# A change to a kernel

A Trainium2 kernel in raw Bass. Each change is traced through the code before it is run; then its result is given, and at the end why.

## The inputs

The reference program's inputs, by name, type and shape:

~~~text
L0_attn_x: float32 [16, 512, 256]
L0_attn_w_q: float32 [16, 256]
L0_attn_b_q: float32 [16]
L0_attn_w_k: float32 [16, 256]
L0_attn_b_k: float32 [16]
L0_ffn_weight: float32 [256, 256]
L1_attn_qkv_w: float32 [256, 768]
L1_attn_c1: float32 []
L1_attn_c2: float32 []
L1_attn_conv1_w: float32 [4, 1, 3]
L1_attn_gn_g: float32 [4]
L1_attn_gn_b: float32 [4]
L1_attn_conv2_w: float32 [1, 4, 3]
L1_attn_conv2_b: float32 [1]
L1_attn_ch_w1: float32 [256, 64]
L1_attn_ch_b1: float32 [64]
L1_attn_ch_w2: float32 [64, 256]
L1_attn_ch_b2: float32 [256]
L1_attn_proj_w: float32 [256, 256]
L1_attn_proj_b: float32 [256]
L1_ffn_shared_w1: float32 [512, 256]
L1_ffn_shared_w2: float32 [256, 512]
L1_ffn_expert_w1: float32 [8, 512, 256]
L1_ffn_expert_w2: float32 [8, 256, 512]
L1_ffn_router_w: float32 [8, 256]
L1_ffn_ln_gamma: float32 [256]
L1_ffn_ln_beta: float32 [256]
~~~

## The kernel

This version passes the check below. Parts that the changes do not touch are left out, as marked.

~~~python
import numpy as np
import concourse.bass as bass
from concourse import mybir
from contextlib import ExitStack
F32 = mybir.dt.float32
F32R = mybir.dt.float32r
F16 = mybir.dt.float16
BF16 = mybir.dt.bfloat16
I32 = mybir.dt.int32
ALU = mybir.AluOpType
ACT = mybir.ActivationFunctionType
AX = mybir.AxisListType
P = 128
B, SEQ, D = 16, 512, 256
TOK = B * SEQ
# ... lines 16 to 27 left out
SLOT = 256
NGT = SLOT // P
NF = TOK // SLOT - NE + 1
NHALF = (TOK + NE * (P - 1)) // P - NF * NGT
NPAIR = -(-NHALF // NGT)
# ... lines 33 to 37 left out
NLATE = NF - NEARLY
assert NEARLY <= -(-(BEARLY * SEQ - NE * (SLOT - 1)) // SLOT)
NG = NF + NPAIR
CAP = TOK + SLOT
ROWS = NE * CAP + SLOT
HREC, RREC = D + 1, D + 1
# ... lines 44 to 46 left out
NGR, NGB, NGS, NGY, NGI = 5, 4, 3, 4, 8
# ... lines 48 to 53 left out
PER = {
# ... lines 55 to 59 left out
    "qks": NT, "chw": 4, "Ml": 1, "x3": NT, "HTl": 2, "Sl": FC, "y": NT, "r": 2, "rg": 1, "rout": 8, "acc": 2, "rank": 1, "place": 3, "hid": 1,
        "gTr": 1, "gT": 1, "gTl": 1, "gnb": 1, "gup": FC, "gsilu": FC, "gSh": 1, "gSl": 1, "gdown": NGT, "gy": 1, "gx": 1,
    "gn": NGT,
}
def at(name, b, i=0):
    return PER[name] * b + i + 1
# ... lines 66 to 68 left out
def program(nc, t, ctx):
# ... lines 70 to 92 left out
    before = sb("before", [P, P], BF16)
# ... lines 94 to 97 left out
    mhalf = sb("mhalf", [P, 2 * NT])
# ... lines 99 to 101 left out
    wqk = sb("wqk", [P, DC, P])
    bqk = sb("bqk", [P, 1])
# ... lines 104 to 118 left out
    W0T = sb("W0T", [P, DC, D], F32R)
# ... lines 120 to 130 left out
    e2s = sb("e2s", [P, NE + 1, D])
# ... lines 132 to 153 left out
    bst = ring("bst", 4, [P, NT, 6])
    mv = ring("mv", 4, [P, NT, 2])
    rstd = ring("rstd", 4, [P, NT])
# ... lines 157 to 165 left out
    QS = ring("QS", 2, [P, GC, 6])
# ... lines 167 to 176 left out
    q_exi = sb("q_exi", [P, NF], I32)
    q_offi = sb("q_offi", [P, NF], I32)
    group_w = sb("group_w", [P, NF])
    group_first = sb("group_first", [P, NF])
# ... lines 181 to 214 left out
    S = ring("S", 2, [P, SEQ])
    Sh = sb("Sh", [P, FC, SEQ], F16)
    Sl = sb("Sl", [P, FC, SEQ], F16)
    R = ring("R", 2, [P, NT, RREC])
# ... lines 219 to 264 left out
    G_h = ring("G_h", NGR, [P, NGT, HREC])
    G_r = ring("G_r", NGR, [P, NGT, RREC])
    G_T = ring("G_T", NGB, [P, 2, DC, SLOT], F16)
    G_y = ring("G_y", NGY, [P, NGT, D])
# ... lines 269 to 309 left out
    m_z = sb("m_z", [P, NRUN])
    m_end = sb("m_end", [P, NRUN])
    m_rs = sb("m_rs", [P, NRUN + 1])
    m_d = sb("m_d", [P, NRUN])
    m_dd = sb("m_dd", [P, NRUN])
    m_ex = sb("m_ex", [P, NPAIR * NGT])
    m_e8 = sb("m_e8", [P, NPAIR * NGT])
    m_e16 = sb("m_e16", [P, NPAIR * NGT])
# ... lines 318 to 326 stand in the diff
    xv = t["x"].rearrange("(b j p) d -> b p j d", j=NT, p=P)
    xTv = t["xT"].rearrange("(c p) (b n) -> b p c n", p=P, n=SEQ)
    small = [
        (pw[:], t["pw"].rearrange("(c p) n -> p c n", p=P)),
        (wvT[:], t["wvT"].rearrange("(c p) n -> p c n", p=P)),
        (cw1[:], t["cw1"].rearrange("(c p) n -> p c n", p=P)),
        (cw2[:], t["cw2"]), (cb1[:], t["cb1"]), (cb2[:], t["cb2"]),
        (pb_row[:], t["pb"].to_broadcast([P, D])), (gam[:], t["gam"].to_broadcast([P, D])), (bet[:], t["bet"].to_broadcast([P, D])),
# ... lines 335 to 341 left out
    first = [(wqk[:], t["wqk"].rearrange("(c p) m -> p c m", p=P), "wqk"), (bqk[:], t["bqk"], "bqk"),
             (w0[:], t["w0"].rearrange("(c p) i -> p c i", p=P), "w0l"),
# ... lines 344 to 350 left out
    def half(w, j):
        return (w - NF) * NGT + j
    def tr_bank(w):
        return banks[0 if w < NSINGLE or w % 2 == 0 else 6]
    def up_bank(w, i):
        return banks[((1, 3), (4, 5))[w % 2][i]]
    def down_bank(w):
        return banks[2 if w < NSINGLE or w % 2 == 0 else 7]
    def before_in_bank(w):
# ... lines 360 to 365 stand in the diff
    h_flat = o_h[:].rearrange("p b c j -> p (b c j)")
    sq_flat = o_sq[:].rearrange("p b c j -> p (b c j)")
    A_flat = o_A[:].rearrange("p b c j -> p (b c j)")
    A_one = o_A[:, :, 0, :]
    NO = 27
    NROW = 4
    def sp_program():
        def load_x(b):
# ... lines 374 to 384 left out
        def load_e1(q):
# ... lines 386 to 388 left out
            if q == 1:
                sp.wait_ge(s["et0"], 1)
            elif q >= 2:
                sp.wait_ge(s["et1"], q)
                sp.wait_ge(s["dgm"], q)
            w = t["sw1"] if e == NE else t["ew1"][e]
            sp.dma_start(e1n[:], w.rearrange("(c p) n -> p c n", p=P)).then_inc(s["e0n"], 16)
        def load_e2(q):
# ... lines 397 to 399 left out
            if q >= 1:
                sp.wait_ge(s["et0"], q + 1)
# ... lines 402 to 416 left out
        def pad_rows():
            sp.wait_ge(s["vset"], 1)
# ... lines 419 to 422 left out
        def maxima(b):
            if not NROW <= b < B:
                return
            with nc.allow_non_contiguous_dma(reason="a column of each tile into one row"):
                for j in range(NT):
                    sp.wait_ge(s["max"], at("max", b, j))
                    sp.dma_start(Qs[96:97, j * P:(j + 1) * P].bitcast(F32), NM[b % 2][:, j:j + 1].bitcast(F32)).then_inc(s["nmd"], 16)
        sp.dma_start(wqk[:], first[0][1]).then_inc(s["wqk"], 16)
# ... lines 431 to 470 left out
        def gload(w):
            if not 0 <= w < NG:
# ... lines 473 to 484 left out
            if w == NF:
                sp.wait_ge(s["hpads"], 16 * NE)
                sp.wait_ge(s["mixed"], NMIX)
            if w >= NGR:
                sp.wait_ge(s["gTr"], at("gTr", w - NGR))
                sp.wait_ge(s["gid"], w - NGR + 1)
            if w < NF:
                o = sp.value_load(q_offi[0:1, w:w + 1], min_val=0, max_val=NE * CAP)
                row_of[w] = o
                sp.dma_start(G_h[w % NGR][:], hrec[bass.DynSlice(o, SLOT), :].rearrange("(p j) c -> p j c", p=P)).then_inc(s[f"gath{w % NGR}"], 16)
            else:
                for j in range(NGT):
                    o = sp.value_load(m_offi[0:1, half(w, j):half(w, j) + 1], min_val=0, max_val=NE * CAP)
                    row_of[w, j] = o
                    sp.dma_start(G_h[w % NGR][:, j, :], hrec[bass.DynSlice(o, P), :]).then_inc(s[f"gath{w % NGR}"], 16)
        def rload(w):
            if not 0 <= w < NG:
# ... lines 502 to 508 left out
            if w == NF:
                sp.wait_ge(s["rpads"], 16 * NE)
            if w >= NGR:
                sp.wait_ge(s["gx"], at("gx", w - NGR))
                sp.wait_ge(s["veg"], w - NGR + 1)
            if w < NF:
                sp.dma_start(G_r[w % NGR][:], rrec[bass.DynSlice(row_of[w], SLOT), :].rearrange("(p j) c -> p j c", p=P)).then_inc(s[f"gatr{w % NGR}"], 16)
            else:
                for j in range(NGT):
                    sp.dma_start(G_r[w % NGR][:, j, :], rrec[bass.DynSlice(row_of[w, j], P), :]).then_inc(s[f"gatr{w % NGR}"], 16)
# ... lines 519 to 527 left out
        for w in range(NEARLY):
            gload(w)
            if w < NGR:
                rload(w)
            elif w > NGR:
                rload(w - 1)
        rload(NEARLY - 1)
        for w in range(NEARLY, NG + 4):
# ... lines 536 to 541 left out
        for w in range(NG - NGY, NG):
            sp.wait_ge(s[f"out{w % NGY}"], 16 * NGT * (w // NGY + 1))
    def pe_program():
        def proj(b):
# ... lines 546 to 550 left out
            for c in range(DC):
                last = pe.matmul(banks[0][:], wqk[:, c, :], XT[:, c, :], start=c == 0, stop=c == DC - 1)
# ... lines 553 to 572 left out
        def scoreT(b, k):
# ... lines 574 to 577 left out
            else:
                pe.wait_ge(s["nmd"], 16 * NT * (b - NROW + 1))
# ... lines 580 to 608 left out
        def ffn(b, i):
            if not 0 <= b < B:
                return
            if b == 0 and i == 0:
                pe.wait_ge(s["W0T"], 1)
# ... lines 614 to 617 left out
            for j in (2 * i, 2 * i + 1):
                out = banks[3][:, j % 2 * D:(j % 2 + 1) * D]
                for c in range(DC):
                    pe.matmul(out, T1h[:, c, j * P:(j + 1) * P], W0T[:, c, :], start=c == 0, stop=False)
                    last = pe.matmul(out, T1l[:, c, j * P:(j + 1) * P], W0T[:, c, :], start=False, stop=c == DC - 1)
# ... lines 623 to 697 left out
        def nb(g):
# ... lines 699 to 701 left out
            if g >= 1:
                pe.wait_ge(s["e2s"], g + 2)
            if g == B // GB - 1:
                pe.wait_ge(s["guard"], 20)
# ... lines 706 to 738 left out
        def hT(b, k):
# ... lines 740 to 742 left out
            if b == 0:
                pe.wait_ge(s["guard"], 10)
# ... lines 745 to 814 left out
        def w0sum():
            pe.wait_ge(s["rest"], 1)
            pe.matmul(banks[2][:, 0:1], ones[:], wsum[:, 0:1], start=True, stop=True).then_inc(s["w0sum"], 1)
        def w0T():
# ... lines 819 to 822 left out
            last.then_inc(s["w0T"], 1)
# ... lines 824 to 834 left out
        def rest_gate():
            pe.wait_ge(s["tiny"], NTINY)
            pe.wait_ge(s["rest"], 9)
            pe.wait_ge(s["W0T"], 1)
            for c in range(DC):
                last = pe.matmul(banks[2][:, 0:NE], betc[:, c:c + 1].to_broadcast([P, P]), rw[:, c, :], start=c == 0, stop=c == DC - 1)
            last.then_inc(s["csum"], 1)
        def map_et0(q):
            if not 0 <= q < NMAP:
                return
            pe.wait_ge(s["m0"], 7 * q + 5)
            if q == 1:
                pe.wait_ge(s["e2s"], 1)
# ... lines 848 to 854 left out
            last.then_inc(s["et0"], 1)
        def map_et1(q):
            if not 0 <= q < NMAP:
                return
            pe.wait_ge(s["m1"], 5 * q + 5)
            if q == 1:
                pe.wait_ge(s["ET1"], 1)
            elif q >= 2:
                pe.wait_ge(s["ET0"], q + 1)
# ... lines 864 to 868 left out
            last.then_inc(s["et1"], 1)
        def map_dg(q):
            if not 0 <= q < NMAP:
                return
            pe.wait_ge(s["m1"], 5 * q + 5)
            if q < 2:
                pe.wait_ge(s["ET0"], q + 1)
            else:
                pe.wait_ge(s["ET1"], q + 1)
            for c in range(DC):
                last = pe.matmul(banks[6 if q < 2 else 2][:, c * P:(c + 1) * P], esc[:, 1, c:c + 1].to_broadcast([P, P]), ident[:], start=True, stop=True)
            last.then_inc(s["dgm"], 1)
# ... lines 881 to 889 left out
        def guard_max(w):
            pe.wait_ge(s["guard"], 10 * w + 1)
            if w == 0:
                pe.wait_ge(s["ET1"], 2)
            else:
                pe.wait_ge(s["e2s"], NMAP)
            pe.transpose(banks[2 if w else 7][0:1, 0:P], smax[:, NE + 1:NE + 2], ident[:]).then_inc(s["smaxT"], 1)
        def guard_bound(w):
            pe.wait_ge(s["guard"], 10 * w + 3)
            if w == 0:
                pe.wait_ge(s["e2s"], 2)
            pe.matmul(banks[2 if w else 6][:, 0:1], ones[0:1, :], tmp2[0:1, 4:5], start=True, stop=True).then_inc(s["sbound"], 1)
        def guard_bias(w):
            pe.wait_ge(s["guard"], 10 * w + 4)
            pe.wait_ge(s["ET0"], NMAP if w else 1)
# ... lines 905 to 912 left out
            last.then_inc(s["bias"], 1)
        pe.wait_ge(s["const"], NCONST)
        pe.wait_ge(s["vset"], 4)
        expert_of = {}
        def gTr(w):
            if not 0 <= w < NG:
                return
            pe.wait_ge(s[f"gath{w % NGR}"], gathered(w))
# ... lines 921 to 924 left out
            for c in range(DC):
                for j in range(NGT):
                    o = c * SLOT + j * P
                    last = pe.transpose(tr_bank(w)[:, o:o + P], G_h[w % NGR][:, j, c * P:(c + 1) * P], ident[:])
            last.then_inc(s["gTr"], 1)
        def gup(w, i):
            if not 0 <= w < NG:
                return
            f0 = 2 * i
            if f0 == 0:
                if w == 0:
                    pe.wait_ge(s["early"], NFIRST)
                    pe.wait_ge(s["guard"], 20)
                if w == NEARLY:
                    pe.wait_ge(s["sort"], NSORT)
                if w == NF:
                    pe.wait_ge(s["mixed"], NMIX)
                if w < NF:
                    expert_of[w, 0] = expert_of[w, 1] = bass.DynSlice(pe.value_load(q_exi[0:1, w:w + 1], min_val=0, max_val=NE - 1), 1)
                else:
                    for h in range(NGT):
                        expert_of[w, h] = bass.DynSlice(pe.value_load(m_exi[0:1, half(w, h):half(w, h) + 1], min_val=0, max_val=NE - 1), 1)
# ... lines 947 to 955 left out
            bk, gt = up_bank(w, i), G_T[w % NGB]
            for ff in (f0, f0 + 1):
                o = (ff - f0) * SLOT
                for a, b, e in [(0, SLOT, expert_of[w, 0])] if w < NF else [(j * P, (j + 1) * P, expert_of[w, j]) for j in range(NGT)]:
# ... lines 960 to 963 left out
        def gdown(w, j):
            if not 0 <= w < NG:
                return
            if j == 0:
                pe.wait_ge(s["gSl"], at("gSl", w))
            if j == 0:
                if before_in_bank(w) >= 0:
                    pe.wait_ge(s["gy"], at("gy", before_in_bank(w)))
                elif w > 0:
                    pe.wait_ge(s["y"], at("y", B - 1, 3))
                else:
                    pe.wait_ge(s["ode"], NO * (B // GB))
            for k, (f, x) in enumerate([(f, x) for f in range(FC) for x in (G_Sh, G_Sl)]):
                last = pe.matmul(down_bank(w)[:, j * D:(j + 1) * D], x[w % NGB][:, f, j * P:(j + 1) * P],
                                 E2T[:, expert_of[w, j], f, :], start=k == 0, stop=k == 2 * FC - 1)
            last.then_inc(s["gdown"], 1)
        proj(0)
        w_row()
        w0sum()
        w_all()
        score(0, 0)
        score(0, 1)
        score(0, 2)
        w0T()
# ... lines 988 to 1399 left out
        gdown(11, 0)
        gdown(11, 1)
# ... lines 1402 to 1404 left out
        gdown(12, 0)
        gdown(12, 1)
# ... lines 1407 to 1410 left out
        gdown(13, 0)
        gdown(13, 1)
        for w in range(WLOOP, NG + 7):
# ... lines 1414 to 1416 left out
            gdown(w - 4, 0)
            gdown(w - 4, 1)
    def act_program():
        def qk(b):
# ... lines 1421 to 1425 left out
            act.activation(Qs[0:64, :], banks[0][0:64, :], ACT.Identity, bias=bqk[0:64, :])
            act.activation(Ks[0:64, :], banks[0][64:128, :], ACT.Identity, bias=bqk[64:128, :])
            act.activation(Qs[64:128, :], banks[0][0:64, :], ACT.Identity, bias=bqk[0:64, :]).then_inc(s["qkhi"], 1)
# ... lines 1429 to 1440 left out
        def x1c(b, j):
            if not 0 <= b < B:
                return
            act.wait_ge(s["mv0"], NT * b + j + 1)
            act.activation(X1[:, j, :], X1[:, j, :], ACT.Identity, bias=mv[0][:, j, 0:1], scale=-1.0).then_inc(s["x1c"], 1)
        def sq2(b, j):
# ... lines 1447 to 1451 left out
            if b >= 2 and j == 0:
                act.wait_ge(s["ve1"], b - 1)
            act.activation(junk2[:, j % 2, :], X2[b % NX2][:, j, :], ACT.Square, scale=D ** -0.5 / T_UP,
                           accum_out=SQ2[b % 2][:, j:j + 1]).then_inc(s["sq2"], 1)
        def x2s(b, j):
            if not 0 <= b < B:
                return
            if j == 0:
                act.wait_ge(s["rs1"], b + 1)
# ... lines 1461 to 1463 left out
        def sq3(b, j):
# ... lines 1465 to 1469 left out
            if b >= 2 and j == 0:
                act.wait_ge(s["ve2"], b - 1)
# ... lines 1472 to 1489 left out
        def gate_r(b):
# ... lines 1491 to 1495 left out
            act.activation(R1[:], banks[4][0:RED, 0:1], ACT.Relu, bias=cb1[:], scale=1.0 / (SEQ * T_UP)).then_inc(s["gate_r"], 1)
# ... lines 1497 to 1535 left out
        def hn(b, j):
            if not 0 <= b < B:
                return
            if j == 0:
                act.wait_ge(s["rs2"], b + 1)
# ... lines 1541 to 1543 left out
                if b < 2:
                    act.wait_ge(s["guard"], 10)
            act.activation(HN[b % 2][:, j, 0:D], X2[b % NX2][:, j, :], ACT.Copy, scale=R3[b % 4][:, 0, j:j + 1]).then_inc(s["hn"], 1)
        def HT_(b, k):
# ... lines 1548 to 1550 left out
            if b == B - 1:
                act.wait_ge(s["guard"], 20)
# ... lines 1553 to 1561 left out
        def silu(b, f):
# ... lines 1563 to 1567 left out
            act.activation(S[f % 2][:], banks[(7, 6)[f % 2]][:], ACT.Silu, bias=e1b[:, NE, f:f + 1],
# ... lines 1569 to 1576 left out
        def map_r0(q):
            if not 0 <= q < NMAP:
                return
            act.wait_ge(s["m0"], 7 * q + 3)
            for c in range(FC):
                last = act.activation(e1n[:, c, :], e1n[:, c, :], ACT.Identity, bias=rne[:, 0:1], scale=esr[:, 0, c:c + 1])
            last.then_inc(s["eround0"], 1)
        def map_r1(q):
            if not 0 <= q < NMAP:
                return
            act.wait_ge(s["m1"], 5 * q + 3)
            w = e2n if q else e2n0
            for c in range(DC):
                last = act.activation(w[:, c, :], w[:, c, :], ACT.Identity, bias=rne[:, 0:1], scale=esr[:, 1, c:c + 1])
            last.then_inc(s["eround1"], 1)
        def map_E0(q):
            if not 0 <= q < NMAP:
                return
            act.wait_ge(s["et0"], q + 1)
            b16 = banks[6 if q < 2 else 2][:].bitcast(F16)
            act.activation(E1T[:, expert(q), :, :], b16.rearrange("p (c m) -> p c m", m=FF), ACT.Copy).then_inc(s["ET0"], 1)
        def map_E1(q):
            if not 0 <= q < NMAP:
                return
            act.wait_ge(s["et1"], q + 1)
            b16 = banks[7 if q < 2 else 2][:].bitcast(F16)
            act.activation(E2T[:, expert(q), :, :], b16.rearrange("p (c m) -> p c m", m=D), ACT.Copy).then_inc(s["ET1"], 1)
        def map_s(q):
            if not 0 <= q < NMAP:
                return
            act.wait_ge(s["dgm"], q + 1)
            act.activation(e2s[:, expert(q), :], banks[6 if q < 2 else 2][:, 0:D], ACT.Copy).then_inc(s["e2s"], 1)
# ... lines 1609 to 1623 left out
        def W0T_():
            act.wait_ge(s["rest"], 8)
            for c in range(DC):
                last = act.activation(W0T[:, c, :], banks[2][:, c * D:(c + 1) * D], ACT.Identity, bias=tmp2[:, c:c + 1])
            last.then_inc(s["W0T"], 1)
        act.dma_start(bqk[:], first[1][1]).then_inc(s["bqk"], 16)
        act.dma_start(w0[:], first[2][1]).then_inc(s["w0l"], 16)
# ... lines 1631 to 1633 left out
        act.wait_ge(s["vset"], 1)
        act.activation(warm[:], warm[:], ACT.Exp)
        act.wait_ge(s["vset"], 4)
        def gT(w):
            if not 0 <= w < NG:
                return
            act.wait_ge(s["gTr"], at("gTr", w))
            if w >= NGB:
                act.wait_ge(s["gup"], at("gup", w - NGB, FC - 1))
            for c in range(DC):
                last = act.activation(G_T[w % NGB][:, 0, c, :], tr_bank(w)[:, c * SLOT:(c + 1) * SLOT], ACT.Copy, scale=gamc[:, c:c + 1])
            last.then_inc(s["gT"], 1)
        expert_of = {}
        def gsilu(w, i):
            if not 0 <= w < NG:
                return
            f0 = 2 * i
            if f0 == 0:
                if w == 0:
                    act.wait_ge(s["early"], NFIRST)
                    act.wait_ge(s["guard"], 20)
                if w == NEARLY:
                    act.wait_ge(s["sort"], NSORT)
                if w == NF:
                    act.wait_ge(s["mixed"], NMIX)
                if w < NF:
                    expert_of[w, 0] = expert_of[w, 1] = bass.DynSlice(act.value_load(q_exi[0:1, w:w + 1], min_val=0, max_val=NE - 1), 1)
                else:
                    for h in range(NGT):
                        expert_of[w, h] = bass.DynSlice(act.value_load(m_exi[0:1, half(w, h):half(w, h) + 1], min_val=0, max_val=NE - 1), 1)
# ... lines 1664 to 1669 left out
            for ff in (f0, f0 + 1):
                o = (ff - f0) * SLOT
                for a, b, e in [(0, SLOT, expert_of[w, 0])] if w < NF else [(j * P, (j + 1) * P, expert_of[w, j]) for j in range(NGT)]:
                    last = act.activation(G_S[w % NGS][:, ff, a:b], bk[:, o + a:o + b], ACT.Silu, bias=e1b[:, e, ff], scale=e1s[:, e, ff])
                last.then_inc(s["gsilu"], 1)
        def gSh(w):
            if not 0 <= w < NG:
                return
            act.wait_ge(s["gsilu"], at("gsilu", w, FC - 1))
            if w >= NGB:
                act.wait_ge(s["gdown"], at("gdown", w - NGB, NGT - 1))
            elif w < NGB - 1:
                act.wait_ge(s["r"], at("r", B - 5 + w, 1))
            else:
                act.wait_ge(s["x3"], at("x3", B - 1, NT - 1))
# ... lines 1685 to 1691 stand in the diff
            act.activation(yj, yj, ACT.Identity, bias=gnb4[w % 4][:, j:j + 1], scale=rstd[w % 4][:, j:j + 1]).then_inc(s["gn"], 1)
        qk(0)
        map_r0(0)
        nmr_(0)
        W0T_()
        exp(0, 0)
        exp(0, 1)
# ... lines 1699 to 2092 left out
    def dve_program():
        def mv_(b, j):
            if not 0 <= b < B:
                return
            dve.wait_ge(s["bn0"], NT * b + j + 1)
            if b >= 1:
                dve.wait_ge(s["ve0"], b)
                dve.wait_ge(s["x1c"], at("x1c", b - 1, j))
            dve.bn_aggr(mv[0][:, j, :], bst[0][:, j, :]).then_inc(s["mv0"], 1)
        def ve0(b):
            if not 0 <= b < B:
                return
            dve.wait_ge(s["mv0"], NT * (b + 1))
            if b >= 1:
                dve.wait_ge(s["ve1"], b)
            dve.tensor_scalar(rstd[0][:], mv[0][:, :, 1], LN_EPS / T_UP ** 2, LN_EPS * LN_EPS / T_UP ** 2, ALU.mult, ALU.add).then_inc(s["ve0"], 1)
        def ve1(b):
# ... lines 2110 to 2112 left out
            dve.wait_ge(s["ve0"], b + 1)
            if b >= 1:
                dve.wait_ge(s["rs1"], b)
            dve.tensor_tensor(rstd[1][:], SQ2[b % 2][:], rstd[0][:], ALU.add).then_inc(s["ve1"], 1)
        def ve2(b):
# ... lines 2118 to 2120 left out
            if b >= 2:
                dve.wait_ge(s["rs2"], b - 1)
            dve.tensor_scalar(V3[b % 2][:, 0], SQ3[b % 2][:], 1.0 + LN_EPS, LN_EPS * LN_EPS * T_UP ** 2, ALU.mult, ALU.add)
            dve.tensor_scalar(V3[b % 2][:, 1], SQ3[b % 2][:], LN_EPS * T_UP ** 2, None, ALU.add).then_inc(s["ve2"], 1)
        def qklo(b):
# ... lines 2126 to 2129 left out
            dve.scalar_tensor_tensor(Ks[64:96, :], banks[0][64:96, :], bqk[64:96, :], Ks[0:32, :].bitcast(F32),
                                     ALU.add, ALU.subtract).then_inc(s["qklo"], 1)
# ... lines 2132 to 2146 left out
        def x1(b, i):
# ... lines 2148 to 2153 left out
            dve.scalar_tensor_tensor(X1[:, i, :], banks[(1, 0)[i % 2]][:, 0:D], RI[b % 2][:, i:i + 1], X[b % 2][:, i, 0:D],
                                     ALU.mult, ALU.subtract).then_inc(s["x1"], 1)
        def bn0(b, j):
# ... lines 2157 to 2159 left out
            if b >= 1:
                dve.wait_ge(s["mv0"], NT * (b - 1) + j + 1)
            dve.bn_stats(bst[0][:, j, :], X1[:, j, :]).then_inc(s["bn0"], 1)
        def T1l_(b, c):
# ... lines 2164 to 2166 left out
            dve.tensor_tensor(T1l[:, c, :], banks[3][:], T1h[:, c, :].bitcast(F32), ALU.subtract).then_inc(s["T1l"], 1)
# ... lines 2168 to 2186 left out
        def TTl_(b, c):
# ... lines 2188 to 2190 left out
            dve.tensor_tensor(TTl[:, c, :], banks[3][:], TTh[:, c, :], ALU.subtract).then_inc(s["TTl"], 1)
        def qks(b, j):
# ... lines 2193 to 2198 left out
            dve.bn_stats(QS[g % 2][:, col, :], banks[(5, 5, 4, 5)[j]][:]).then_inc(s["qks"], 1)
# ... lines 2200 to 2217 left out
        def Ml_(b):
# ... lines 2219 to 2221 left out
            dve.tensor_tensor(Ml[:, :, 0:D], banks[4][:].rearrange("p (m n) -> p m n", m=DC), Mh[:, :, 0:D],
                              ALU.subtract).then_inc(s["Ml"], 1)
# ... lines 2224 to 2233 left out
        def HTl_(b, k):
# ... lines 2235 to 2237 left out
            dve.scalar_tensor_tensor(ht(b)[:, 1, k, :], banks[6 + k][:], gamc[:, k:k + 1], ht(b)[:, 0, k, :], ALU.mult,
                                     ALU.subtract).then_inc(s["HTl"], 1)
# ... lines 2240 to 2272 left out
        def Sl_(b, f):
# ... lines 2274 to 2276 left out
            dve.scalar_tensor_tensor(Sl[:, f, :], S[f % 2][:], sdn[:, 0:1], Sh[:, f, :], ALU.mult, ALU.subtract).then_inc(s["Sl"], 1)
# ... lines 2278 to 2298 left out
        def rg(b):
# ... lines 2300 to 2302 left out
            dve.wait_ge(s["rs2"], b + 1)
# ... lines 2304 to 2308 left out
        def ode(g, k):
            if not 0 <= g < B // GB:
                return
            st = QS[g % 2][:].rearrange("p n (h f) -> p n h f", h=2)
# ... lines 2313 to 2528 left out
        def map0(q, k):
# ... lines 2530 to 2532 left out
            if k == 0:
                if q >= 1:
                    dve.wait_ge(s["m0"], 7 * q)
                dve.wait_ge(s["e0n"], 16 * (q + 1))
                ins = dve.tensor_reduce(sc, e1n[:], AX.X, ALU.add, apply_absolute_value=True)
            elif k == 1:
                dve.wait_ge(s["m0"], 7 * q + 1)
                ins = dve.tensor_scalar(sc, sc, 1.0 / D, 1e-5, ALU.mult, ALU.max)
            elif k == 2:
                dve.wait_ge(s["m0"], 7 * q + 2)
                ins = dve.reciprocal(rs, sc)
            elif k == 3:
                dve.wait_ge(s["eround0"], q + 1)
                ins = dve.tensor_scalar(e1n[:], e1n[:], RNE + 1.0, RNE, ALU.min, ALU.subtract)
            elif k == 4:
                dve.wait_ge(s["m0"], 7 * q + 4)
# ... lines 2549 to 2555 left out
            ins.then_inc(s["m0"], 1)
        def map1(q, k):
# ... lines 2558 to 2561 left out
            if k == 0:
                if q >= 1:
                    dve.wait_ge(s["m1"], 5 * q)
                    dve.wait_ge(s["dgm"], q)
                dve.wait_ge(s["e1n"], 16 * (q + 1))
                ins = dve.tensor_reduce(sc, w[:], AX.X, ALU.add, apply_absolute_value=True)
            elif k == 1:
                dve.wait_ge(s["m1"], 5 * q + 1)
                ins = dve.tensor_scalar(sc, sc, 1.0 / FF, 1e-5, ALU.mult, ALU.max)
            elif k == 2:
                dve.wait_ge(s["m1"], 5 * q + 2)
                ins = dve.reciprocal(rs, sc)
            elif k == 3:
                dve.wait_ge(s["eround1"], q + 1)
                ins = dve.tensor_scalar(w[:], w[:], RNE + 1.0, RNE, ALU.min, ALU.subtract)
            else:
                dve.wait_ge(s["m1"], 5 * q + 4)
                ins = dve.tensor_scalar(wq, w[:], -1.0, None, ALU.max)
            ins.then_inc(s["m1"], 1)
# ... lines 2581 to 2586 left out
        def guard(w, k):
            es = slice(0, NE) if w else slice(NE, NE + 1)
            bk = banks[2 if w else 6]
            if 10 * w + k >= 1:
                dve.wait_ge(s["guard"], 10 * w + k)
            if k == 0:
                dve.wait_ge(s["m0"], 7 * NMAP if w else 7)
                ins = dve.tensor_reduce(smax[:, NE + 1:NE + 2], smax[:, es], AX.X, ALU.max)
            elif k == 1:
                dve.wait_ge(s["smaxT"], w + 1)
# ... lines 2597 to 2599 left out
            elif k == 3:
                dve.wait_ge(s["sbound"], w + 1)
# ... lines 2602 to 2608 left out
            elif k == 7:
                ins = dve.tensor_scalar(e2s[:, es], e2s[:, es], sup[:, w:w + 1], None, ALU.mult)
            elif k == 8:
                dve.wait_ge(s["bias"], w + 1)
# ... lines 2613 to 2616 left out
            ins.then_inc(s["guard"], 1)
# ... lines 2618 to 2660 left out
        def rest(k):
# ... lines 2662 to 2665 left out
            if k == 0:
                dve.wait_ge(s["w0l"], 16)
                ins = dve.tensor_reduce(wsum[:, 0:1], w0[:], AX.XY, ALU.add, apply_absolute_value=True)
            elif k == 1:
                dve.wait_ge(s["w0sum"], 1)
# ... lines 2671 to 2677 left out
            elif k == 5:
                ins = dve.tensor_scalar(w0[:], w0[:], RNE, None, ALU.subtract)
            elif k == 6:
                dve.wait_ge(s["w0T"], 1)
# ... lines 2682 to 2687 left out
            elif k == 9:
                ins = dve.tensor_tensor(q, q, kk, ALU.subtract)
# ... lines 2690 to 2692 left out
            elif k == 11:
                ins = dve.scalar_tensor_tensor(l[:, :, :, 0], both, w_up[:], h[:, :, :, 0], ALU.mult, ALU.subtract)
            elif k == 12:
                ins = dve.tensor_scalar(h[:, :, :, 1], q, w_up[:], None, ALU.mult)
            elif k == 13:
                ins = dve.scalar_tensor_tensor(l[:, :, :, 1], q, w_up[:], h[:, :, :, 1], ALU.mult, ALU.subtract)
# ... lines 2699 to 2703 left out
            elif k in (16, 17):
                if k == 16:
                    dve.wait_ge(s["wsc"], NWSC)
                ins = dve.tensor_scalar(pw[:, k - 16, :], pw[:, k - 16, :], tmp2[:, k - 14:k - 13], m_up[:], ALU.subtract, ALU.mult)
# ... lines 2708 to 2711 left out
            elif k == 20:
                ins = dve.tensor_scalar(pb_row[:], pb_row[:], tmp2[:, 6:7], T_UP, ALU.subtract, ALU.mult)
            elif k == 21:
                dve.wait_ge(s["csum"], 1)
# ... lines 2716 to 2733 left out
            elif k in (33, 35):
                ins = dve.tensor_tensor(rw[:], rw[:], RW3[:, :, (k - 33) // 2, :], ALU.subtract)
# ... lines 2736 to 2757 left out
            elif k == 48:
                ins = dve.tensor_tensor(bet16[:, :, 1], betc[:], bet16[:, :, 0], ALU.subtract)
# ... lines 2760 to 2767 left out
        dve.memset(rpad0[:, D:D + 1], LN_EPS).then_inc(s["vset"], 1)
        dve.memset(Qs[:].bitcast(F32), 0.0)
        dve.memset(Ks[:].bitcast(F32), 0.0).then_inc(s["vset"], 1)
        dve.wait_ge(s["vset"], 2)
# ... lines 2772 to 2774 left out
        dve.wait_ge(s["const"], NCONST)
        dve.tensor_copy(identr[:], ident[:])
        dve.wait_ge(s["wqk"], 16)
        dve.tensor_scalar(wqk[:, :, 0:64], wqk[:, :, 0:64], QK ** -0.5, None, ALU.mult).then_inc(s["vset"], 1)
        dve.wait_ge(s["bqk"], 16)
        dve.tensor_scalar(bqk[0:64, :], bqk[0:64, :], QK ** -0.5, None, ALU.mult).then_inc(s["vset"], 1)
        expert_of = {}
        def gy(w):
            if not 0 <= w < NG:
                return
            if w == 0:
                dve.wait_ge(s["early"], NFIRST)
            if w == NEARLY:
                dve.wait_ge(s["sort"], NSORT)
            if w == NF:
                dve.wait_ge(s["mixed"], NMIX)
            if w < NF:
                expert_of[w, 0] = bass.DynSlice(dve.value_load(q_exi[0:1, w:w + 1], min_val=0, max_val=NE - 1), 1)
# ... lines 2793 to 2798 stand in the diff
            sums = down_bank(w)[:].rearrange("p (j d) -> p j d", j=NGT)
            if w < NF:
                last = dve.tensor_tensor(G_y[w % NGY][:], sums, e2s[:, expert_of[w, 0], :].to_broadcast([P, NGT, D]), ALU.mult)
            else:
                for j in range(NGT):
# ... lines 2804 to 2836 stand in the diff
            dve.wait_ge(s["gT"], at("gT", w))
            for c in range(DC):
                last = dve.scalar_tensor_tensor(G_T[w % NGB][:, 1, c, :], tr_bank(w)[:, c * SLOT:(c + 1) * SLOT], gamc[:, c:c + 1],
                                                G_T[w % NGB][:, 0, c, :], ALU.mult, ALU.subtract)
            last.then_inc(s["gTl"], 1)
        def gSl(w):
            if not 0 <= w < NG:
                return
            dve.wait_ge(s["gSh"], at("gSh", w))
            dve.scalar_tensor_tensor(G_Sl[w % NGB], G_S[w % NGS][:], sdn[:, 1:2], G_Sh[w % NGB], ALU.mult, ALU.subtract).then_inc(s["gSl"], 1)
# ... lines 2847 to 2903 left out
        bn0(0, 0)
# ... lines 2905 to 2911 left out
        bn0(0, 1)
# ... lines 2913 to 2920 left out
        bn0(0, 2)
# ... lines 2922 to 2926 left out
        bn0(0, 3)
# ... lines 2928 to 2957 left out
        ve0(0)
# ... lines 2959 to 2961 left out
        ve1(0)
# ... lines 2963 to 2967 left out
        bn0(1, 0)
# ... lines 2969 to 2972 left out
        bn0(1, 1)
        bn0(1, 2)
# ... lines 2975 to 2984 left out
        bn0(1, 3)
# ... lines 2986 to 2990 left out
        ve0(1)
# ... lines 2992 to 3006 left out
        ve1(1)
        guard(0, 0)
# ... lines 3009 to 3012 left out
        bn0(2, 0)
# ... lines 3014 to 3017 left out
        bn0(2, 1)
        map0(2, 0)
        mv_(2, 1)
        bn0(2, 2)
# ... lines 3022 to 3026 left out
        bn0(2, 3)
# ... lines 3028 to 3030 left out
        guard(0, 1)
        x2p(1)
        T1l_(2, 0)
        guard(0, 2)
# ... lines 3035 to 3039 left out
        guard(0, 3)
# ... lines 3041 to 3047 left out
        guard(0, 4)
# ... lines 3049 to 3056 left out
        guard(0, 5)
# ... lines 3058 to 3065 left out
        ve0(2)
        ve1(2)
# ... lines 3068 to 3071 left out
        guard(0, 6)
        map0(2, 4)
        guard(0, 7)
# ... lines 3075 to 3090 left out
        bn0(3, 0)
        ode(0, 24)
        map0(2, 5)
        bn0(3, 1)
# ... lines 3095 to 3097 left out
        guard(0, 8)
# ... lines 3099 to 3102 left out
        bn0(3, 2)
        guard(0, 9)
# ... lines 3105 to 3113 left out
        bn0(3, 3)
# ... lines 3115 to 3117 left out
        ve2(0)
# ... lines 3119 to 3527 left out
        guard(1, 6)
        TTl_(15, 0)
        place(12, 2)
        guard(1, 7)
# ... lines 3532 to 3535 left out
        guard(1, 8)
# ... lines 3537 to 3545 left out
        guard(1, 9)
# ... lines 3547 to 3609 left out
        ve2(14)
# ... lines 3611 to 3625 left out
        ve2(15)
# ... lines 3627 to 3803 left out
        mix(10)
        for w in range(WLOOP, NG + 7):
            gbn(w - 7, 0)
            gbn(w - 7, 1)
            gmv(w - 7, 0)
            gTl(w - 2)
            gmv(w - 7, 1)
# ... lines 3811 to 3818 stand in the diff
                return
            pool.wait_ge(s["ve1"], b + 1)
            if b >= 2:
                pool.wait_ge(s["x2s"], at("x2s", b - 2, 3))
            pool.tensor_tensor(R2[b % 2][:], rstd[1][:], mhalf[:, 0:NT], ALU.pow).then_inc(s["rs1"], 1)
        def power2(b):
            if not 0 <= b < B:
                return
            pool.wait_ge(s["ve2"], b + 1)
# ... lines 3828 to 3830 left out
            pool.tensor_tensor(R3[b % 4][:].rearrange("p k j -> p (k j)"), V3[b % 2][:].rearrange("p k j -> p (k j)"), mhalf[:],
                               ALU.pow).then_inc(s["rs2"], 1)
        def gnr(g):
# ... lines 3834 to 3836 left out
            pool.tensor_tensor(o_rs[:], o_rs[:], mhalf[:, 0:2 * GB], ALU.pow).then_inc(s["gnr"], 1)
        def hid(b):
# ... lines 3839 to 3842 left out
            else:
                pool.wait_ge(s["guard"], 10)
# ... lines 3845 to 3861 left out
        def step(ins):
            ins.then_inc(s["const"], 1)
            n[0] += 1
            pool.wait_ge(s["const"], n[0])
        n = [0]
        for m, v in ((ident, 0.0), (ident16, 0.0), (identb, 0.0), (maskb, 0.0), (maskbT, 0.0), (ones, 1.0), (onesb, 1.0),
                     (before, 0.0), (from_prev, 0.0), (from_next, 0.0), (edge_prev, 0.0), (edge_next, 0.0),
                     (mhalf, -0.5)):
# ... lines 3870 to 3887 left out
        pool.iota(group_w[:].bitcast(I32), pattern=[[1, NF]], base=0, channel_multiplier=0)
        pool.iota(half_w[:].bitcast(I32), pattern=[[1, NPAIR * NGT]], base=NF * NGT, channel_multiplier=0)
        pool.iota(expert_first[:].bitcast(I32), pattern=[[CAP, NE]], base=0, channel_multiplier=0)
        step(pool.iota(group_first[:].bitcast(I32), pattern=[[SLOT, NF]], base=0, channel_multiplier=0))
# ... lines 3892 to 3894 left out
        step(pool.tensor_copy(group_first[:], group_first[:].bitcast(I32)))
        step(pool.tensor_copy(ebase[:], expert_first[:]))
        assert n[0] == NCONST
        def gid_(w):
            if not 0 <= w < NG:
                return
            pool.wait_ge(s[f"gath{w % NGR}"], gathered(w))
# ... lines 3902 to 3909 stand in the diff
            pool.tensor_tensor(r_, r_, mhalf[:, 0:NGT], ALU.pow).then_inc(s["rsg"], 1)
# ... lines 3911 to 3917 stand in the diff
        power1(0)
        power1(1)
        power1(2)
        gnr(0)
        hid(0)
        power2(0)
        power1(3)
        power2(1)
# ... lines 3926 to 4008 left out
        scatter(0, 0)
        gpower(2)
        scatter(0, 1)
        scatter(1, 0)
        scatter(1, 1)
# ... lines 4014 to 4021 left out
        scatter(2, 0)
        scatter(2, 1)
        rsc(14, 0)
        rsc(14, 1)
        scatter(3, 0)
        gid_(10)
        scatter(4, 0)
        scatter(3, 1)
# ... lines 4030 to 4032 left out
        scatter(4, 1)
# ... lines 4034 to 4036 left out
        scatter(5, 0)
        rsc(15, 0)
        scatter(5, 1)
        rsc(15, 1)
        rsc(15, 2)
        scatter(6, 0)
        gpower(7)
        scatter(6, 1)
        gpower(8)
        scatter(7, 0)
        gid_(13)
        scatter(7, 1)
        rsc(15, 3)
        gpower(9)
        scatter(8, 0)
        scatter(8, 1)
        gpower(10)
        scatter(9, 0)
        scatter(9, 1)
        scatter(10, 0)
        gpower(11)
        gid_(14)
        scatter(10, 1)
        scatter(11, 0)
        gpower(12)
# ... lines 4062 to 4071 stand in the diff
    pe_program()
    act_program()
    dve_program()
    pool_program()
def kernel(**inputs):
    import concourse.bacc as bacc
    from concourse.bass_utils import run_bass_kernel_spmd
    a = {k: np.ascontiguousarray(v) for k, v in inputs.items()}
    x = a["L0_attn_x"].reshape(TOK, D)
    wqk = np.zeros((D, 4, 32), x.dtype)
    bqk = np.zeros((4, 32, 1), x.dtype)
    for s, (w, b) in enumerate([("w_q", "b_q")] * 2 + [("w_k", "b_k")] * 2):
        rows = slice(s % 2 * QK, s % 2 * QK + QK)
        wqk[:, s, rows] = a["L0_attn_" + w].T
        bqk[s, rows, 0] = a["L0_attn_" + b]
    wall = a["L1_attn_qkv_w"]
    arrays = {
        "x": x, "xT": np.ascontiguousarray(x.T), "wqk": wqk.reshape(D, P), "bqk": bqk.reshape(P, 1),
# ... lines 4090 to 4107 left out
~~~

## The check

Each version is built for the chip and then run in the instruction-level simulator with its race detector on. The run must end, and the outputs must be finite and agree with the reference within bounds. A version can fail by a data race, a semaphore race, a deadlock, NaN or inf, wrong values, a read of memory that it has not written, or a refusal by the build. The simulator fills memory that was never written with NaN and refuses most reads of bytes that still belong to an earlier tile.

## Change 1, to the kernel above

~~~diff
--- before.py
+++ after.py
@@ -318,9 +318,9 @@
     m_off = sb("m_off", [P, NPAIR * NGT])
     names = (
         "X0 X1 XT wall small tiny zero hrec0 hrec1 rrec0 rrec1 e0n e1n gath0 gath1 gath2 gath3 gath4 gatr0 gatr1 gatr2 gatr3 gatr4 hpads rpads gid out0 out1 out2 out3 "
-        "const pset vset rest w0sum w0T W0T m0 m1 eround0 eround1 et0 et1 ET0 ET1 dgm e2s guard smaxT sbound "
+        "const vset rest w0sum w0T W0T m0 m1 eround0 eround1 et0 et1 ET0 ET1 dgm e2s guard smaxT sbound "
         "ode nb gn1 gn2 nb2 osum gnr oexp oexp2 "
-        "nmd bn0 bng mv0 mvg ve0 ve1 ve2 veg rs1 rs2 rsg csum bias padrow wqk bqk w0l "
+        "nmd bn0 bng mv0 mvg ve0 ve1 ve2 veg rs1 rs2 rsg gnl lastd csum bias wqk bqk w0l "
         "early sort mixed wsc wscT wscB mscB "
     ).split() + list(PER)
     s = {n: ctx.enter_context(nc.semaphore(n)) for n in names}
@@ -360,6 +360,9 @@
         if w < NSINGLE or w % 2 == 0:
             return w - 1 if w <= NSINGLE else w - 2
         return w - 2 if w - 2 >= NSINGLE else -1
+    def scaled(w):
+        return NGT * (w + 1) if w < NF else NGT * NF + w - NF + 1
+    LAST = NG - 1
     def gathered(w):
         return sum(16 if v < NF else 16 * NGT for v in range(w % NGR, w + 1, NGR))
     GW = GB * CH * NT
@@ -1685,7 +1688,7 @@
                 act.wait_ge(s["u"], at("u", B - 1, 1))
             act.activation(G_Sh[w % NGB], G_S[w % NGS][:], ACT.Copy, scale=sdn[:, 1:2]).then_inc(s["gSh"], 1)
         def gn(w, j):
-            if not 0 <= w < NG:
+            if not 0 <= w < LAST or w >= NF and j:
                 return
             act.wait_ge(s["gnb"], at("gnb", w))
             yj = G_y[w % NGY][:, j, :]
@@ -2793,6 +2796,8 @@
             else:
                 for h in range(NGT):
                     expert_of[w, h] = bass.DynSlice(dve.value_load(m_exi[0:1, half(w, h):half(w, h) + 1], min_val=0, max_val=NE - 1), 1)
+            if w == LAST:
+                return
             dve.wait_ge(s["gdown"], at("gdown", w, NGT - 1))
             if w >= NGY:
                 dve.wait_ge(s[f"out{w % NGY}"], 16 * NGT * (w // NGY))
@@ -2804,33 +2809,64 @@
                     last = dve.tensor_tensor(G_y[w % NGY][:, j:j + 1, :], sums[:, j:j + 1, :], e2s[:, expert_of[w, j], :], ALU.mult)
             last.then_inc(s["gy"], 1)
         def gx(w):
-            if not 0 <= w < NG:
+            if not 0 <= w < LAST:
                 return
             dve.wait_ge(s["gy"], at("gy", w))
             dve.wait_ge(s[f"gatr{w % NGR}"], gathered(w))
             dve.tensor_tensor(G_y[w % NGY][:], G_y[w % NGY][:], G_r[w % NGR][:, :, 0:D], ALU.add).then_inc(s["gx"], 1)
         def gbn(w, j):
-            if not 0 <= w < NG:
+            if not 0 <= w < LAST:
                 return
             dve.wait_ge(s["gx"], at("gx", w))
             dve.bn_stats(bst[w % 4][:, j, :], G_y[w % NGY][:, j, :]).then_inc(s["bng"], 1)
         def gmv(w, j):
-            if not 0 <= w < NG:
+            if not 0 <= w < LAST:
                 return
             dve.wait_ge(s["bng"], NGT * w + j + 1)
             dve.bn_aggr(mv[w % 4][:, j, :], bst[w % 4][:, j, :]).then_inc(s["mvg"], 1)
         def gve(w):
-            if not 0 <= w < NG:
+            if not 0 <= w < LAST:
                 return
             dve.wait_ge(s["mvg"], NGT * (w + 1))
             if w >= 4:
-                dve.wait_ge(s["gn"], at("gn", w - 4, NGT - 1))
+                dve.wait_ge(s["gn"], scaled(w - 4))
+            if w - 4 >= NF:
+                dve.wait_ge(s["gnl"], w - 4 - NF + 1)
             dve.tensor_tensor(rstd[w % 4][:, 0:NGT], mv[w % 4][:, 0:NGT, 1], G_r[w % NGR][:, :, D], ALU.add).then_inc(s["veg"], 1)
         def gnb_(w):
-            if not 0 <= w < NG:
+            if not 0 <= w < LAST:
                 return
             dve.wait_ge(s["rsg"], w + 1)
             dve.scalar_tensor_tensor(gnb4[w % 4][:], mv[w % 4][:, 0:NGT, 0], -1.0, rstd[w % 4][:, 0:NGT], ALU.mult, ALU.mult).then_inc(s["gnb"], 1)
+        def gnl(w):
+            if not NF <= w < LAST:
+                return
+            dve.wait_ge(s["rsg"], w + 1)
+            yj = G_y[w % NGY][:, 1, :]
+            dve.tensor_scalar(yj, yj, mv[w % 4][:, 1, 0:1], rstd[w % 4][:, 1:2], ALU.subtract, ALU.mult).then_inc(s["gnl"], 1)
+        def last_sums(j):
+            y, m, st = G_y[LAST % NGY][:, j:j + 1, :], mv[LAST % 4][:, j, :], bst[LAST % 4][:, j, :]
+            v = rstd[LAST % 4][:, j:j + 1]
+            if j == 0:
+                dve.wait_ge(s[f"out{LAST % NGY}"], 16 * NGT * (LAST // NGY))
+                dve.wait_ge(s[f"gatr{LAST % NGR}"], gathered(LAST))
+                dve.wait_ge(s["gn"], scaled(LAST - 4))
+                dve.wait_ge(s["gnl"], LAST - 4 - NF + 1)
+            dve.wait_ge(s["gdown"], at("gdown", LAST, j))
+            sums = down_bank(LAST)[:].rearrange("p (j d) -> p j d", j=NGT)[:, j:j + 1, :]
+            dve.tensor_tensor(y, sums, e2s[:, expert_of[LAST, j], :], ALU.mult).then_inc(s["lastd"], 1)
+            dve.wait_ge(s["lastd"], 5 * j + 1)
+            dve.tensor_tensor(y, y, G_r[LAST % NGR][:, j:j + 1, 0:D], ALU.add).then_inc(s["lastd"], 1)
+            dve.wait_ge(s["lastd"], 5 * j + 2)
+            dve.bn_stats(st, y[:, 0, :]).then_inc(s["lastd"], 1)
+            dve.wait_ge(s["lastd"], 5 * j + 3)
+            dve.bn_aggr(m, st).then_inc(s["lastd"], 1)
+            dve.wait_ge(s["lastd"], 5 * j + 4)
+            dve.tensor_tensor(v, m[:, 1:2], G_r[LAST % NGR][:, j, D:D + 1], ALU.add).then_inc(s["lastd"], 1)
+        def last_scale(j):
+            dve.wait_ge(s["rsg"], LAST + 1 + j)
+            yj = G_y[LAST % NGY][:, j, :]
+            dve.tensor_scalar(yj, yj, mv[LAST % 4][:, j, 0:1], rstd[LAST % 4][:, j:j + 1], ALU.subtract, ALU.mult).then_inc(s["lastd"], 1)
         def gTl(w):
             if not 0 <= w < NG:
                 return
@@ -3811,8 +3847,14 @@
             gve(w - 7)
             gSl(w - 5)
             gy(w - 6)
+            if w - 6 == LAST:
+                last_sums(0)
             gnb_(w - 7)
+            gnl(w - 7)
             gx(w - 6)
+        last_sums(1)
+        last_scale(0)
+        last_scale(1)
     def pool_program():
         def power1(b):
             if not 0 <= b < B:
@@ -3902,8 +3944,12 @@
             if w >= NGI:
                 pool.wait_ge(s[f"out{w % NGY}"], 16 * NGT * ((w - NGI) // NGY + 1))
             pool.tensor_copy(Gid[w % NGI][:], G_h[w % NGR][:, :, D].bitcast(I32)).then_inc(s["gid"], 1)
+        def last_power(j):
+            pool.wait_ge(s["lastd"], 5 * j + 5)
+            r_ = rstd[LAST % 4][:, j:j + 1]
+            pool.tensor_tensor(r_, r_, mhalf[:, 0:1], ALU.pow).then_inc(s["rsg"], 1)
         def gpower(w):
-            if not 0 <= w < NG:
+            if not 0 <= w < LAST:
                 return
             pool.wait_ge(s["veg"], w + 1)
             r_ = rstd[w % 4][:, 0:NGT]
@@ -3911,7 +3957,14 @@
         def scatter(w, j):
             if not 0 <= w < NG:
                 return
-            pool.wait_ge(s["gn"], at("gn", w, j))
+            if w == LAST:
+                pool.wait_ge(s["lastd"], 10 + j + 1)
+            elif w < NF:
+                pool.wait_ge(s["gn"], at("gn", w, j))
+            elif j == 0:
+                pool.wait_ge(s["gn"], scaled(w))
+            else:
+                pool.wait_ge(s["gnl"], w - NF + 1)
             pool.wait_ge(s["gid"], w + 1)
             pool.indirect_dma_start(t["out"], bass.IndirectOffsetOnAxis(Gid[w % NGI][:, j:j + 1], 0),
                                     G_y[w % NGY][:, j, :], None, bounds_check=TOK - 1, oob_is_err=False).then_inc(s[f"out{w % NGY}"], 16)
@@ -4062,10 +4115,18 @@
         scatter(11, 1)
         gid_(15)
         for w in range(WLOOP, NG + 7):
+            if w - 6 == LAST:
+                break
+            if w - 5 == LAST:
+                last_power(0)
             scatter(w - 6, 0)
+            if w - 5 == LAST:
+                last_power(1)
             gpower(w - 5)
             scatter(w - 6, 1)
             gid_(w - 2)
+        scatter(LAST, 0)
+        scatter(LAST, 1)
     NFIRST = 10
     NCONST, NREST, NSORT, NMIX, NWSC = 7, 50, 11, 11, 17
     sp_program()
~~~

### Trace

1. The hunks in order.
 - Names: `pset` and `padrow` go, `gnl` and `lastd` come.
 - Helpers `scaled` and `LAST = NG - 1`.
 - ACT `gn`: skips LAST, and skips j=1 for w >= NF.
 - DVE `gy`: at LAST it loads the expert registers and returns.
 - `gx`, `gbn`, `gmv`, `gve`, `gnb_` stop before LAST; `gve` gets new counts.
 - New DVE functions `gnl`, `last_sums`, `last_scale`, touching G_y, mv, bst, rstd, down_bank(LAST), G_r and e2s.
 - DVE loop: calls added at the end.
 - Pool: `last_power`, `gpower` shortened, `scatter` waits changed, loop tail rewritten.

2. Names. Two semaphores leave and two enter, so the total is unchanged. No printed line uses `s["pset"]` or `s["padrow"]`: `pad_rows` shows `vset`, and the gathers show `hpads` and `rpads`. The remaining lines of `pad_rows` are left out.

3. Counts of `gn`. For w < NF, ACT increments twice, so `at("gn", w, j)` = 2w + j + 1. From NF on it increments once. `scaled(NF-1)` = 2NF, `scaled(NF)` = 2NF + 1 and `scaled(LAST-1)` = 2NF + LAST - NF. These are exactly the increments made. The printed readers are `gve`, `last_sums` and `scatter`, and all use the new count.

4. Does `gnl` run for every w from NF to LAST-1? The last unrolled `gdown(13, ...)` is followed by a loop with `gdown(w - 4, 0)`, so WLOOP is 18 and the first loop trip calls `gnl(11)`, which returns if NF > 11. NE's line is left out; NF = 33 - NE, so NE = 8 gives 25. The final useful trip, w = NG+5, calls `gnl(LAST-1)`. The count `w - NF + 1` matches `scatter` and `gve`.

5. Hazards of `gnl(w)`. It rewrites `G_y[w % NGY][:, 1, :]`, read earlier by `gbn(w,1)`. It waits `rsg >= w+1`, which follows `veg`, `mvg`, `bng` and `gx` in turn, so the reads are ordered. ACT's `gn(w,0)` touches only half 0 and columns 0 of rstd and gnb4. Is mv overwritten by `gmv(w+4)` too early? That follows `gy(w+4)`, which waits for out of w, and scatter j=1 of w waits `gnl`. Closed. For rstd, `gve` waits both `scaled(w-4)` and `gnl`. As an operand form, `tensor_scalar` with two fp32 [P,1] pointers is legal, and (y - mean) * rstd equals the earlier affine.

6. `lastd` counts. `last_sums(0)` makes 1 to 5 and `last_sums(1)` 6 to 10. Their waits are 5j+1 to 5j+4, each met only by the operation just before. `last_scale` makes 11 and 12; `scatter(LAST, j)` waits 10 + j + 1 = 11 and 12. Only DVE increments it, and the Trainium skill says VectorE's queue is strict FIFO. `rsg` reaches LAST through `gpower`, then LAST+1 and LAST+2 through `last_power`; `last_scale(j)` waits LAST+1+j. Agreement.

7. Deadlock at the tail? Pool at w = NG+3 does `scatter(LAST-2,0)`, `gpower(LAST-1)`, `scatter(LAST-2,1)`. At NG+4 it does `last_power(0)` (lastd 5), `scatter(LAST-1,0)`, `last_power(1)` (lastd 10), `scatter(LAST-1,1)`. DVE at NG+5 reaches `last_sums(0)` after `gve(LAST-1)`; it needs out of LAST-4, which Pool issued at NG+1 and NG+2's earlier trips. Then `gnb_(LAST-1)` needs rsg LAST, already given by `gpower(LAST-1)`. `last_sums(1)` needs no Pool step beyond that. `gid_(LAST)` came at w = NG+1, before the break. One general check: Pool's `gpower(v)` precedes `scatter(v-1,1)`, while DVE makes `gnl(v-1)` at trip v+6 and `gve(v)` at v+7, so neither waits on the other backwards. No cycle.

8. Waits that disappear with LAST. SP's `rload` asks for `gx` and `veg` of w - 5 at most, and PE's `gdown` asks for `gy` of `before_in_bank`, less than LAST. All are still incremented. SP's final wait of 16 * NGT * (w // NGY + 1) per slot is met, since two scatters remain for LAST.

9. Buffers of `last_sums(0)`. The out wait is 32 * (LAST // 4), the prior uses of that G_y slot; `gatr` uses `gathered(LAST)`; rstd's earlier readers are covered by `scaled(LAST-4)` and gnl. Shapes: y is [P,1,D], e2s slice [P,1,D], sums [P,1,D], v and the G_r column [P,1]. All fit.

10. The PSUM read. The removed path was `dve.wait_ge(s["gdown"], at("gdown", w, NGT - 1))`: both halves done before the bank is read. The new line is `dve.wait_ge(s["gdown"], at("gdown", LAST, j))`, which for j=0 is 2*LAST + 1. PE issues `gdown(w - 4, 0)` and then `gdown(w - 4, 1)` directly. Half 1 writes `down_bank(w)[:, j * D:(j + 1) * D]`, columns 256 to 511, and half 0 columns 0 to 255: bytes 0 to 1023 and 1024 to 2047 of one 2 KiB bank, on all 128 partitions. So after the first half's increment, PE's 2 * FC matmuls write the bank that DVE's `tensor_tensor(y, sums, ...)` reads.

11. Does another wait order them? In `gdown`, the waits under `if j == 0` are on gSl and on gy of an earlier group; nothing for j=1 waits on DVE. In `last_sums(0)`, out, gatr, gn and gnl belong to LAST-4 or to loads. Nothing ties half 1 to the read. The Trainium skill on PSUM states that a TensorE write and a VectorE read of one bank and quadrant collide even at disjoint columns, and that a guard goes by bank, not by address.

12. Could time separate them? DVE runs gy, gnb_, gx of LAST-1 and several small operations between `gSl(LAST)` and the read, so half 1 may often be finished. That is timing only, not an order. `last_sums(1)` waits for both halves and is clean.

13. Weighing: counts, slots and progress close. The single open place is the read of down_bank(LAST) in `last_sums(0)` with `gdown(LAST, 1)` unordered in the same bank. The forecast is a race by PSUM bank conflict; the doubt is whether the check flags disjoint columns that happen not to overlap in time.

Verdict before the run: it fails with a data race (chance of passing: 36 in 100).

### Result

The version failed with a data race.

~~~text
PsumBankConflict: PSUM bank conflict (core 0): DVE READ(bank7) and the earlier PE WRITE(bank7) both use PSUM bank 7, partitions 0-31, and nothing orders them: the earlier instruction is PE instruction #4959 and engine DVE is only synchronized with PE instructions through #4951.
Prior Instruction I-10780 :  PE Matmult out=[dt.float32@bank7_set+256:[[512, 128], [1, 256]]] in=[dt.float16@E2T_90_set:R[PE_tmp_10777][[9216, 128], [1, 256]], dt.float16@split0_271_set+1920:[[2048, 128], [1, 128]]] start_tensor_calc=False stop_tensor_calc=True tile_size=(128, 128) tile_position=(0, 0)  update:S[gdown]++1
Current Instruction I-21007 : DVE TensorTensor out=[dt.float32@G_y3_267_set:[[512, 128], [1, 256]]] in=[dt.float32@bank7_set:[[512, 128], [1, 256]], dt.float32@e2s_95_set:R[DVE_tmp_21012][[2304, 128], [1, 256]]] op=AluOpType.mult  update:S[lastd]++1
~~~

## Trying a fix

Steps 10 and 11 found it. PE #4959 is the last matmul of `gdown(LAST, 1)`, at `bank7_set+256`; DVE's `lastd` read at `bank7_set` is synchronized only through #4951, eight matmuls earlier, the end of half 0. The `gdown` wait must cover both halves.

~~~diff
--- before.py
+++ after.py
@@ -2853,5 +2853,5 @@
                 dve.wait_ge(s["gn"], scaled(LAST - 4))
                 dve.wait_ge(s["gnl"], LAST - 4 - NF + 1)
-            dve.wait_ge(s["gdown"], at("gdown", LAST, j))
+            dve.wait_ge(s["gdown"], at("gdown", LAST, NGT - 1))
             sums = down_bank(LAST)[:].rearrange("p (j d) -> p j d", j=NGT)[:, j:j + 1, :]
             dve.tensor_tensor(y, sums, e2s[:, expert_of[LAST, j], :], ALU.mult).then_inc(s["lastd"], 1)
~~~

Both reads of `down_bank(LAST)` now follow the second `gdown` increment, and no later group writes that bank. PE issues half 1 directly after half 0 and waits there on nothing from `last_sums`, so no cycle arises. The separate halves after the read, all `lastd` and `rsg` counts and the space stay unchanged. The remaining risk is a fault in the new tail that the bank conflict hid, though steps 6 to 9 close on recount. Chance of passing: 90 in 100.

The patched version passed the check.

The run confirms that with `NGT - 1` in the wait the check passes; the patched version was not run on a chip. The patch cures the fault. It gives up the overlap of the work on half 0 with the matmuls of half 1; the separate `last_sums`, `last_power` and `last_scale` remain. For j=1 the count is unchanged. The forecast's "steps 6 to 9 close on recount" holds for their conclusions: step 7 places a scatter wrongly.

## Why change 1 failed

The rule is from the PSUM page of the Trainium skill: guard by bank and quadrant, since disjoint columns still collide. Before the change, `gy` waited for `at("gdown", w, NGT - 1)`, so both halves were done before any read. On a chip an overlap would raise `PSUM_COLLISION` and mostly corrupt the read, if timing lets the two meet (not run).

The trace in hindsight. Step 10 decided it, with step 11 closing off any other order. Two side details are false. Step 7: "issued at NG+1 and NG+2's earlier trips"; `scatter(w - 6, ...)` sends both halves of LAST-4 at w = NG+1. Step 12: "gy, gnb_, gx of LAST-1"; in trip NG+4 `gnb_(w - 7)` is of LAST-2. Neither touches the verdict. Step 4 used NE = 8 as a condition, its line being left out; the stride 2304 = 9 · 256 of `e2s` in the message fits it. Step 2 rested on the left-out part of `pad_rows`. The failing run settles step 13's doubt: disjoint columns in one bank and quadrant are flagged between two engines when nothing orders them. The patched version passed with the names and the tail's counts and slots as the change made them.

To carry over. When a wait for all parts of a PSUM bank is split into a wait per part, check whether the other part, which another engine may still be writing, lies in the same bank and quadrant; disjoint columns do not protect the read.
